# A change to a kernel

A Trainium2 kernel in raw Bass. Each change is traced through the code before it is run; then its result is given, and at the end why.

## The inputs

From the reference program:

~~~python
kernel_name = 'mk_macaron_d1_jaxref_r8_69a2a2'
_drawn_inputs = setup_inputs
def setup_inputs(seed: int=0):
    np.random.seed(seed)
    _w = jnp.asarray
    def _L0_attn_setup():
        import jax, jax.numpy as jnp
        import numpy as np
        COSINE_SIM_SCALE = 8.0
        LN_EPS = 1e-05
        HEADS = 8
        def _l2norm(t, eps=1e-12):
            return t * jax.lax.rsqrt(jnp.sum(t * t, axis=-1, keepdims=True) + eps)
        key = jax.random.key(seed)
        k1, k2, k3 = jax.random.split(key, 3)
        b, n, dim = (2, 256, 128)
        inner = 64
        return {'x': jax.random.normal(k1, (b, n, dim), dtype=jnp.float32), 'ln_w': jnp.ones((dim,), dtype=jnp.float32), 'ln_b': jnp.zeros((dim,), dtype=jnp.float32), 'w_qkv': jax.random.normal(k2, (dim, 3 * inner), dtype=jnp.float32) * 0.02, 'w_out': jax.random.normal(k3, (inner, dim), dtype=jnp.float32) * 0.02}
    _L0_attn_in = _L0_attn_setup()
    def _L0_ffn_setup():
        import jax, jax.numpy as jnp
        import numpy as np
        TEMPERATURE = 0.5
        CAPACITY_FACTOR = 1.25
        TOP_K = 1
        key = jax.random.key(seed)
        ks = jax.random.split(key, 5)
        B, S, D, H, E = (4, 256, 128, 256, 8)
        s = 0.02
        return {'x': jax.random.normal(ks[0], (B, S, D), jnp.float32), 'gate_w': jax.random.normal(ks[1], (E, D), jnp.float32) * s, 'gate_b': jnp.zeros((E,), jnp.float32), 'rms_w': jnp.ones((E,), jnp.float32), 'w1': jax.random.normal(ks[2], (E, D, H), jnp.float32) * s, 'b1': jnp.zeros((E, H), jnp.float32), 'w2': jax.random.normal(ks[3], (E, H, D), jnp.float32) * s, 'b2': jnp.zeros((E, D), jnp.float32)}
    _L0_ffn_in = _L0_ffn_setup()
    _d = {'L0_attn_x': _L0_attn_in['x'], 'L0_attn_ln_w': _L0_attn_in['ln_w'], 'L0_attn_ln_b': _L0_attn_in['ln_b'], 'L0_attn_w_qkv': _L0_attn_in['w_qkv'], 'L0_attn_w_out': _L0_attn_in['w_out'], 'L0_ffn_gate_w': _L0_ffn_in['gate_w'], 'L0_ffn_gate_b': _L0_ffn_in['gate_b'], 'L0_ffn_rms_w': _L0_ffn_in['rms_w'], 'L0_ffn_w1': _L0_ffn_in['w1'], 'L0_ffn_b1': _L0_ffn_in['b1'], 'L0_ffn_w2': _L0_ffn_in['w2'], 'L0_ffn_b2': _L0_ffn_in['b2']}
    _x0 = _d['L0_attn_x']
    _d['L0_attn_x'] = jax.random.normal(jax.random.fold_in(jax.random.key(seed), 1), (2, 1024, 128), dtype=_x0.dtype)
    del _x0
    return _d
def setup_inputs(seed=0):
    import zlib
    import numpy as np
    out = dict(_drawn_inputs(seed))
    spreads = {'L0_attn_ln_w': (1.0, 0.6),
     'L0_attn_ln_b': (0.0, 0.8),
     'L0_ffn_gate_b': (0.0, 0.8),
     'L0_ffn_rms_w': (1.0, 0.6),
     'L0_ffn_b1': (0.0, 0.1),
     'L0_ffn_b2': (0.0, 0.1)}
    factors = {'L0_attn_w_qkv': 4.813, 'L0_attn_w_out': 4.617, 'L0_ffn_gate_w': 8.0}
    for name, (base, spread) in spreads.items():
        noise = np.random.default_rng([zlib.crc32(name.encode()), seed]).standard_normal(out[name].shape)
        drawn = base * np.exp(spread * noise) if base else spread * noise
        out[name] = jnp.asarray(drawn.astype(out[name].dtype))
    for name, factor in factors.items():
        out[name] = (out[name] * factor).astype(out[name].dtype)
    return out
~~~

## The kernel

This version passes the check below. Parts that the changes do not touch are left out, as marked.

~~~python
from contextlib import ExitStack
import concourse.bass as bass
import numpy as np
from concourse import mybir
from concourse.alu_op_type import AluOpType as ALU
P = 128
BATCH, SEQ, DIM = 2, 1024, 128
TOKENS = BATCH * SEQ
TILES = TOKENS // P
GROUP_TILES = 4
GROUP = GROUP_TILES * P
GROUPS = TOKENS // GROUP
EXPERTS, HIDDEN = 8, 256
CHUNKS = EXPERTS * HIDDEN // P
# ... lines 15 to 18 left out
RING = 4
VECTOR_ROUNDS = ((1, 2, 5, 7, 11, 13, 15), (1, 3, 6, 7, 12, 13, 15))
HEADS, HEAD_DIM = 8, 8
INNER = HEADS * HEAD_DIM
QUADS = 2
ROW = 32
# ... lines 25 to 28 left out
S_SETS = 3
# ... lines 30 to 32 left out
Q_GROUPS = SEQ // GROUP
# ... lines 34 to 42 left out
BANK_H, BANK_Y, BANK_LN, BANK_YT, BANK_GATE = 0, 4, 5, 5, 7
# ... lines 44 to 48 left out
def score_items(q_group):
    full = [[(kt, 0, GROUP, 0)] for kt in range(GROUP_TILES * q_group)]
# ... lines 51 to 53 left out
def build(nc, x, ln_w, ln_b, w_qkv, w_out, gate_w, gate_b, rms_w, w1, b1, w2, b2, out):
    f32, f32r, f16 = mybir.dt.float32, mybir.dt.float32r, mybir.dt.float16
# ... lines 56 to 61 left out
    with ctx:
        def sb(name, shape, dt=f32):
            return ctx.enter_context(nc.sbuf_tensor(name, shape, dt))
        def sem(name):
            return ctx.enter_context(nc.semaphore(name))
        x_sb = sb("x_sb", [P, TILES, DIM])
        xT_hi = sb("xT_hi", [P, TOKENS], f32r)
        xT_lo = sb("xT_lo", [P, TOKENS], f32r)
        xf = sb("xf", [P, 2, GROUP])
        w_raw = sb("w_raw", [P, 2 * CHUNKS * P])
        w1_raw, w2_raw = w_raw[:, 0:CHUNKS * P], w_raw[:, CHUNKS * P:2 * CHUNKS * P]
# ... lines 73 to 76 left out
        h = sb("h", [P, RING, GROUP])
        h_hi = sb("h_hi", [P, RING, GROUP], f32r)
        h_lo = sb("h_lo", [P, RING, GROUP], f32r)
        yT = sb("yT", [P, GROUP])
# ... lines 81 to 88 left out
        ident16 = sb("ident16", [P, P], f16)
# ... lines 90 to 98 left out
        logits = sb("logits", [P, GROUP_TILES, EXPERTS])
        gate_tmp = sb("gate_tmp", [P, GROUP_TILES, EXPERTS])
        gate_ms = sb("gate_ms", [P, GROUP_TILES])
        gate_rms = sb("gate_rms", [P, GROUP_TILES])
        gate_max = sb("gate_max", [P, GROUP_TILES])
        gate_tanh = sb("gate_tanh", [P, GROUP_TILES, EXPERTS])
        gate_sum = sb("gate_sum", [P, GROUP_TILES])
        gate_half = sb("gate_half", [P, GROUP_TILES])
        sq = sb("sq", [P, GROUP_TILES, 2 * INNER])
        ss = sb("ss", [P, GROUP_TILES, 2 * HEADS])
        seed = sb("seed", [P, GROUP_TILES, 2 * HEADS], mybir.dt.int32)
        rnorm = sb("rnorm", [P, GROUP_TILES, 2 * HEADS])
        newton = sb("newton", [P, GROUP_TILES, 2 * HEADS])
        qk_raw = sb("qk_raw", [P, GROUP_TILES, 2 * INNER])
        qkn = sb("qkn", [P, 2, GROUP_TILES * HEADS, HEAD_DIM])
# ... lines 114 to 121 stand in the diff
        rden = sb("rden", [P, GROUP_TILES, 4])
        o_tok = sb("o_tok", [P, GROUP_TILES, INNER])
        o_feat = sb("o_feat", [INNER, GROUP])
        ps = ctx.enter_context(nc.psum_tensor("ps", [P, 8, GROUP], f32))
        x_in = [sem(f"x_in{g}") for g in range(GROUPS)]
        small_in, b2_in, rows_in, wqkv_in, wout_in = (sem(n) for n in ("small_in", "b2_in", "rows_in", "wqkv_in", "wout_in"))
        w1_in = [sem(f"w1_in{k}") for k in range(WEIGHT_PARTS)]
        w2_in = [sem(f"w2_in{k}") for k in range(WEIGHT_PARTS)]
        out_stored = sem("out_stored")
        const_self, const_ready = sem("const_self"), sem("const_ready")
        small_t, cols_ready = sem("small_t"), sem("cols_ready")
        w1_hi_ready, w1_ready = sem("w1_hi_ready"), sem("w1_ready")
        w2_hi_ready, w2_ready = sem("w2_hi_ready"), sem("w2_ready")
        bn_done, mv_done, var_done, rstd_done, xn_done, ln_t, xf_done = (
            [sem(f"{n}_{kind}") for kind in ("ffn", "att")]
            for n in ("bn_done", "mv_done", "var_done", "rstd_done", "xn_done", "ln_t", "xf_done"))
        hi_done, xT_ready = sem("hi_done"), sem("xT_ready")
        gate_mm, gate_logits_done, gate_self, gate_rms_done, gate_shifted, gate_tanh_done, gate_ready = (
            sem(n) for n in ("gate_mm", "gate_logits_done", "gate_self", "gate_rms_done", "gate_shifted", "gate_tanh_done",
                             "gate_ready"))
        up_done, gelu_done, h_hi_done, split_done, down_done = (
            sem(n) for n in ("up_done", "gelu_done", "h_hi_done", "split_done", "down_done"))
        y_evac, y_t, resid = sem("y_evac"), sem("y_t"), sem("resid")
# ... lines 145 to 152 stand in the diff
        steps = []
        for u, (b, qg, quad) in enumerate(units):
            items = score_items(qg)
            for k, item in enumerate(items):
                for pair in range(2):
                    steps.append(dict(unit=u, b=b, qg=qg, quad=quad, pair=pair, item=item, first=(k == 0),
                                      last=(k == len(items) - 1), local=k,
                                      diagonal=any(kt >= GROUP_TILES * qg for kt, *_ in item)))
        masks_until, n_masks = [], 0
        for st in steps:
            n_masks += len(st["item"]) if st["diagonal"] else 0
            masks_until.append(n_masks)
        quad_steps = len(steps) // 2
        quads_until_unit = [max(i for i, st in enumerate(steps) if st["unit"] == u) // 2 + 1 for u in range(len(units))]
# ... lines 167 to 170 left out
        jobs = [(u0 + 1, "rows", 0), (u0 + 2, "q_stack", LAST - 1), (u0 + 3, "k_stack", LAST - 1),
                (u1 + 1, "rows", 1), (u1 + 2, "features", 1), (u1 + 3, "project", 1),
                (u1 + 4, "ln", LAST), (u1 + 5, "qk", LAST), (u1 + 6, "v", LAST), (u2 + 4, "rows", 2),
                (u2 + 5, "q_stack", LAST), (u2 + 6, "k_stack", LAST)]
        for u in range(3, len(units) - 1):
            at = last_quad[u] + 1
            jobs.append((at, "rows", u))
# ... lines 178 to 182 left out
        jobs += [(quad_steps, "rows", u), (quad_steps, "features", u), (quad_steps, "project", u)]
        assert len({at for at, *_ in jobs}) == len(jobs) - 2
        job_number = {(kind, arg): n for n, (_, kind, arg) in enumerate(jobs)}
# ... lines 186 to 192 left out
        def rounded_until(layer, F, c):
            first, second = (len(chunks) for chunks in VECTOR_ROUNDS)
            here = sum(i <= c for i in VECTOR_ROUNDS[layer])
            return first * F + here if layer == 0 else second * F + (first - second) * GROUPS + here
        def ffn_groups(eng, layer, group):
            group(0)
            if layer == 0:
                for g in range(1, GROUPS - 1):
                    group(g)
            else:
                with eng.Fori(1, GROUPS - 1) as g:
                    group(g)
            group(GROUPS - 1)
        def schedule(layer, first, last):
# ... lines 207 to 212 stand in the diff
                done = NEWTON_OPS * p + 4 * step
                if done:
                    eng.wait_ge(newton_done, done)
                eng.tensor_tensor(newton[:, :, :], rnorm[:, :, :], rnorm[:, :, :], ALU.mult).then_inc(newton_done, 1)
                eng.wait_ge(newton_done, done + 1)
                eng.tensor_tensor(newton[:, :, :], newton[:, :, :], ss[:, :, :], ALU.mult).then_inc(newton_done, 1)
                eng.wait_ge(newton_done, done + 2)
                eng.tensor_scalar(newton[:, :, :], newton[:, :, :], -0.5, 1.5, ALU.mult, ALU.add).then_inc(newton_done, 1)
                eng.wait_ge(newton_done, done + 3)
                eng.tensor_tensor(rnorm[:, :, :], rnorm[:, :, :], newton[:, :, :], ALU.mult).then_inc(newton_done, 1)
        def low_features(eng, g):
            part = ds(g * GROUP, GROUP)
            eng.tensor_tensor(xT_lo[:, part], xf[:, FFN, :], xT_hi[:, part].bitcast(f32), ALU.subtract).then_inc(xT_ready, 1)
        def unit_vectors(eng, p):
            if p < LAST:
                eng.wait_ge(qkv_copied, p + 1)
            else:
                eng.wait_ge(job_emptied, job_number["qk", p] + 1)
# ... lines 231 to 233 left out
            for which in range(2):
                eng.tensor_tensor(
# ... lines 236 to 238 left out
                    .to_broadcast([P, GROUP_TILES, HEADS, HEAD_DIM]), ALU.mult).then_inc(qkn_done, 1)
        def high_parts():
            return ((q_stack[:, :, 0:2 * HEAD_DIM].rearrange("p h (a d) -> p h a d", a=2), 0),
                    (k_stack[:, :, :].rearrange("p h (a b d) -> p h a b d", a=2, b=2)[:, :, :, 0, :], 1))
        def twice(which):
            return qkn[:, which, :, :].unsqueeze(2).to_broadcast([P, GROUP_TILES * HEADS, 2, HEAD_DIM])
        def low_parts(eng, p):
            eng.wait_ge(hi16_done, 2 * p + 2)
            for stack, which, at in ((q_stack, 0, 2 * HEAD_DIM), (k_stack, 1, HEAD_DIM)):
                eng.tensor_tensor(stack[:, :, at:at + HEAD_DIM], qkn[:, which, :, :], stack[:, :, 0:HEAD_DIM],
# ... lines 249 to 251 left out
        def _(sp):
            w1_v = w1.rearrange("e d h -> d e h")
            w2_v = w2.rearrange("e (c p) d -> p (e c) d", p=P)
            sp.dma_start(x_sb[:, 0:4, :], x_d[:, 0:4, :]).then_inc(x_in[0], 16)
            def load_w1(k):
                sp.dma_start(w1_raw[:, PART * k:PART * k + PART].rearrange("d (e h) -> d e h", e=2),
                             w1_v[:, 2 * k:2 * k + 2, :]).then_inc(w1_in[k], 16)
            def load_w2(k):
                sp.dma_start(w2_raw[:, PART * k:PART * k + PART].rearrange("p (c d) -> p c d", c=4),
                             w2_v[:, 4 * k:4 * k + 4, :]).then_inc(w2_in[k], 16)
            load_w1(0)
            sp.dma_start(small[0:CHUNKS, :], b1.rearrange("e (c p) -> (e c) p", p=P)).then_inc(small_in, 16)
            sp.dma_start(small[CHUNKS:CHUNKS + 1, :], ln_w.unsqueeze(0)).then_inc(small_in, 16)
            sp.dma_start(small[CHUNKS + 1:CHUNKS + 2, :], ln_b.unsqueeze(0)).then_inc(small_in, 16)
            sp.dma_start(small[CHUNKS + 2:SMALL, :], gate_w).then_inc(small_in, 16)
            sp.dma_start(b2_sb[:, :], b2).then_inc(b2_in, 16)
            load_w2(0)
            load_w1(1)
            load_w2(1)
            load_w1(2)
            sp.dma_start(gate_b_row[:, :], gate_b.partition_broadcast(P)).then_inc(rows_in, 16)
            sp.dma_start(rms_w_row[:, :], rms_w.partition_broadcast(P)).then_inc(rows_in, 16)
            load_w2(2)
            load_w1(3)
            load_w2(3)
            for g in range(1, GROUPS):
# ... lines 278 to 294 stand in the diff
                    sp.wait_ge(resid, GROUP_TILES * GROUPS + t1)
                    sp.dma_start(out_d[:, t0:t1, :], x_sb[:, t0:t1, :]).then_inc(out_stored, 16)
            sp.wait_ge(out_stored, 16 * (GROUPS + 1))
        @block.tensor
        def _(pe):
            def ln_transpose(kind, n, others):
                at_start = isinstance(n, int) and n == 0 and kind == FFN
                if not at_start:
                    pe.wait_ge(xn_done[kind], GROUP_TILES * n + GROUP_TILES)
                pe.wait_ge(xf_done[kind], n)
                pe.wait_ge(xf_done[1 - kind], others)
                for i in range(GROUP_TILES):
                    if at_start:
                        pe.wait_ge(xn_done[kind], i + 1)
                    m = pe.transpose(ps[:, BANK_LN, P * i:P * i + P], xn[:, kind, i, :], ident[:, :])
                m.then_inc(ln_t[kind], 1)
            def gate_product(F):
                pe.wait_ge(xf_done[FFN], F + 1)
                pe.wait_ge(gate_logits_done, F)
                for i in range(GROUP_TILES):
                    m = pe.matmul(ps[:, BANK_GATE, EXPERTS * i:EXPERTS * i + EXPERTS], xf[:, FFN, P * i:P * i + P],
                                  cols[:, COL_GATE:COL_GATE + EXPERTS], start=True, stop=True)
                m.then_inc(gate_mm, 1)
            def up(F, c, g):
# ... lines 319 to 321 left out
                bank = ps[:, BANK_H + c % RING, :]
                w = slice(P * c, P * c + P)
                cols_g = ds(g * GROUP, GROUP)
                pe.matmul(bank, w1_hi[:, w], xT_hi[:, cols_g], start=True, stop=False)
                pe.matmul(bank, w1_hi[:, w], xT_lo[:, cols_g], start=False, stop=False)
                pe.matmul(bank, w1_lo[:, w], xT_hi[:, cols_g], start=False, stop=True).then_inc(up_done, 1)
            def down(F, c):
                pe.wait_ge(split_done, CHUNKS * F + c + 1)
                if isinstance(F, int) and F == 0 and c % 4 == 0:
                    pe.wait_ge(w2_ready, c // 4 + 1)
                w = slice(P * c, P * c + P)
                y = ps[:, BANK_Y, :]
# ... lines 334 to 336 left out
            def y_transposes(F, bank=BANK_YT, ln_groups=GROUPS, att_groups=LAST):
                pe.wait_ge(y_evac, F + 1)
                if bank == BANK_LN:
# ... lines 340 to 344 left out
                for i in range(GROUP_TILES):
                    m = pe.transpose(ps[:, bank, P * i:P * i + P], yT[:, P * i:P * i + P], ident[:, :])
                m.then_inc(y_t, 1)
            def ffn_group(layer, g):
# ... lines 349 to 353 left out
                for c in range(CHUNKS):
                    if c:
                        down(F, c)
                    if c + LAG < CHUNKS:
                        if layer == 0 and g == 0 and (c + LAG) % 4 == 0:
                            pe.wait_ge(w1_ready, (c + LAG) // 4 + 1)
# ... lines 360 to 365 left out
                        if layer or not first:
                            pe.wait_ge(y_evac, F)
                        down(F, 0)
                        if not first:
                            y_transposes(F - 1, ln_groups=F + 1, att_groups=g - 1 if operands else LAST)
                    if layer == 1 and first and c in (2, 4, 6):
                        fill(len(jobs) - 4 + c // 2)
                    if c == at["gate_product"]:
                        if operands and g >= 3:
                            pe.wait_ge(kT_done, g - 2)
                        if operands and g >= 2:
                            pe.wait_ge(qkv_copied, g - 1)
                        if layer == 1 and first:
                            pe.wait_ge(job_emptied, len(jobs))
# ... lines 380 to 386 stand in the diff
                        if layer or not first:
                            pe.wait_ge(resid, GROUP_TILES * F)
                        ln_transpose(FFN, F + 1, max(g - 1, 0) if layer == 0 else LAST)
                    if operands and g >= 2 and c == at["qk_transpose"]:
                        stack_transposes(g - 2)
                    if operands and g >= 1 and c == at["att_transpose"]:
                        pe.wait_ge(resid, GROUP_TILES * F)
                        ln_transpose(ATT, g - 1, min(g + 2, GROUPS))
                    if operands and g >= 1 and c == at["att_qkv"]:
                        qkv_products(g - 1)
            def qkv_products(p):
                if p == 0:
                    pe.wait_ge(wqkv_in, 16)
                pe.wait_ge(xf_done[ATT], p + 1)
                if p == LAST - 1:
                    pe.wait_ge(qT_done, p)
                else:
                    pe.wait_ge(gate_logits_done, p + 2)
                    pe.wait_ge(qT_done, p)
                    pe.wait_ge(kT_done, p)
                for i in range(GROUP_TILES):
                    m = pe.matmul(ps[:, qkv_banks(p)[i // 2], 192 * (i % 2):192 * (i % 2) + 192], xf[:, ATT, P * i:P * i + P],
                                  wqkv_sb[:, :], start=True, stop=True)
                m.then_inc(qkv_mm, 1)
            def transpose_stack(stack, bank):
                dst = ps[:, bank, :].bitcast(f16)
                for quad in range(QUADS):
                    for i in range(GROUP_TILES):
                        src = stack[:, HEADS * i + 4 * quad:HEADS * i + 4 * quad + 4, :].rearrange("p h r -> p (h r)")
                        m = pe.transpose(dst[:, GROUP * quad + P * i:GROUP * quad + P * i + P], src, ident16[:, :])
                return m
            def stack_transposes(p):
                pe.wait_ge(stack_done, 2 * p + 2)
                pe.wait_ge(qkv_copied, p + 1)
                pe.wait_ge(gate_logits_done, p + 3)
                pe.wait_ge(qT_done, p)
                pe.wait_ge(kT_done, p)
                transpose_stack(q_stack, BANK_QT)
                transpose_stack(k_stack, BANK_KT).then_inc(stack_t, 1)
            def scores(s):
# ... lines 427 to 440 stand in the diff
                st = steps[s]
                bank = output_bank(st["unit"])
                if st["first"] and st["unit"] == 0:
                    pe.wait_ge(kT_done, LAST - 1)
                if st["first"] and st["unit"] == 1:
                    pe.wait_ge(resid, GROUP_TILES * GROUPS)
                if st["first"] and st["unit"] > 1:
                    pe.wait_ge(job_emptied, sum(at < k for at, *_ in jobs))
                if st["diagonal"]:
                    pe.wait_ge(mask_done, masks_until[s + 1])
                else:
                    pe.wait_ge(exp_done, s + 2)
                for n, (kt, q0, width, at) in enumerate(st["item"]):
                    for j in range(4):
                        m = pe.matmul(ps[ROW * j:ROW * j + ROW, bank, q0:q0 + width],
                                      v_ones[:, SEQ // P * st["b"] + kt, 4 * st["quad"] + j, :],
                                      probs[:, (s + j // 2) % P_SLOTS, j % 2, at:at + width],
                                      start=(st["first"] and n == 0), stop=(st["last"] and n == len(st["item"]) - 1))
                m.then_inc(pv_done, 1)
            def fill(n):
                _, kind, arg = jobs[n]
                bank = ps[:, job_bank(n), :]
                if n:
                    pe.wait_ge(job_emptied, n)
                tiles = [slice(P * i, P * i + P) for i in range(GROUP_TILES)]
                if kind in ("q_stack", "k_stack"):
                    pe.wait_ge(stack_done, 2 * arg + 2)
                    m = transpose_stack(q_stack if kind == "q_stack" else k_stack, job_bank(n))
                elif kind in ("ln", "ffn_ln"):
                    norm = ATT if kind == "ln" else FFN
                    pe.wait_ge(xn_done[norm], GROUP_TILES * (LAST + 1 if kind == "ln" else GROUPS + 1))
                    for i, tile in enumerate(tiles):
                        m = pe.transpose(bank[:, tile], xn[:, norm, i, :], ident[:, :])
                elif kind == "qk":
                    for tile in tiles:
                        m = pe.matmul(bank[:, tile], xf[:, ATT, tile], wqkv_sb[:, 0:2 * INNER], start=True, stop=True)
                elif kind == "v":
                    for i, tile in enumerate(tiles):
                        m = pe.matmul(bank[:, INNER * i:INNER * i + INNER], xf[:, ATT, tile],
                                      wqkv_sb[:, 2 * INNER:3 * INNER], start=True, stop=True)
                elif kind == "rows":
                    pe.wait_ge(o_copied, arg + 1)
                    for tile in tiles:
                        m = pe.transpose(bank[:, tile], oT[:, tile], ident[:, :])
                elif kind == "features":
                    for i, tile in enumerate(tiles):
                        m = pe.transpose(bank[0:INNER, tile], o_tok[:, i, :], ident[:, :])
                elif kind == "project":
                    for tile in tiles:
                        m = pe.matmul(bank[:, tile], o_feat[:, tile], wout_sb[:, :], start=True, stop=True)
                m.then_inc(job_filled, 1)
            pe.wait_ge(const_self, 1)
            for _ in range(WARM_UP):
                pe.matmul(ps[:, BANK_H + RING - 1, 0:P], ones[:, :], ones[:, :], start=True, stop=True)
            pe.wait_ge(const_ready, 1)
            pe.wait_ge(small_in, 64)
            pe.transpose(ps[:, BANK_GATE, 0:SMALL], small[:, :], ident[0:SMALL, 0:SMALL])
            pe.wait_ge(b2_in, 16)
            pe.matmul(ps[:, BANK_GATE, COL_B2:COL_B2 + 1], b2_sb[:, :], ones[0:EXPERTS, 0:1],
                      start=True, stop=True).then_inc(small_t, 1)
            ln_transpose(FFN, 0, 0)
            pe.wait_ge(xT_ready, 1)
            pe.wait_ge(w1_ready, 1)
            for c in range(LAG):
                up(0, c, 0)
            ffn_groups(nc.tensor, 0, lambda g: ffn_group(0, g))
            pe.wait_ge(qT_done, 2)
            pe.wait_ge(wout_in, 16)
            next_job = 0
            for k in range(quad_steps + PV_LAG):
                if k < quad_steps:
# ... lines 512 to 520 stand in the diff
                        if s < S_SETS:
                            if s == 1:
                                pe.wait_ge(gelu_done, CHUNKS * GROUPS)
                            else:
                                pe.wait_ge(qkv_copied, LAST)
                                pe.wait_ge(y_evac, GROUPS)
                                pe.wait_ge(xf_done[FFN], GROUPS)
                        scores(s)
                    if k == 0:
                        y_transposes(LAST, BANK_YT_LAST)
                if k >= PV_LAG:
                    if k == quad_steps + PV_LAG - 1:
                        pe.wait_ge(xT_ready, GROUPS + 1)
                        for c in range(LAG):
                            pe.wait_ge(exp_done, len(steps) - 2 + c // 2 + 1)
# ... lines 536 to 541 left out
            for half, bank in enumerate((BANK_YT, BANK_YT_LAST)):
# ... lines 543 to 545 left out
                for i in halves[half]:
                    m = pe.transpose(ps[:, bank, P * i:P * i + P], yT[:, P * i:P * i + P], ident[:, :])
                m.then_inc(y_t, 1)
        @block.scalar
        def _(act):
            def ffn_features(layer, F, g):
# ... lines 552 to 554 left out
                nc.scalar.activation(xf[:, FFN, :], ps[:, BANK_LN, :], ACT.Copy).then_inc(xf_done[FFN], 1)
                act.wait_ge(xf_done[FFN], F + 1)
                nc.scalar.activation(xT_hi[:, ds(g * GROUP, GROUP)], xf[:, FFN, :], ACT.Copy).then_inc(hi_done, 1)
            def affine_features(p):
                act.wait_ge(ln_t[ATT], p + 1)
                act.wait_ge(qkv_mm, p)
                nc.scalar.activation(xf[:, ATT, :], ps[:, BANK_LN, :], ACT.Identity, bias=cols[:, COL_LNB:COL_LNB + 1],
                                     scale=cols[:, COL_LNW:COL_LNW + 1]).then_inc(xf_done[ATT], 1)
            def qkv_halves(p):
                return [(half, ps[:, qkv_banks(p)[half], 0:384].rearrange("p (t c) -> p t c", t=2)) for half in range(2)]
            def square_qk(p):
                act.wait_ge(qkv_mm, p + 1)
                act.wait_ge(seed_done, SEED_OPS * p)
                for half, qkv in qkv_halves(p):
                    nc.scalar.activation(sq[:, 2 * half:2 * half + 2, :], qkv[:, :, 0:2 * INNER], ACT.Square).then_inc(sq_done, 1)
            def copy_qkv(p):
                act.wait_ge(qkn_done, 2 * p)
                for half, qkv in qkv_halves(p):
                    nc.scalar.activation(qk_raw[:, 2 * half:2 * half + 2, :], qkv[:, :, 0:2 * INNER], ACT.Copy)
                if p == 0:
                    act.wait_ge(const_ready, 3)
                for half, qkv in qkv_halves(p):
                    last = nc.scalar.activation(v_ones[:, 4 * p + 2 * half:4 * p + 2 * half + 2, :, 0:HEAD_DIM],
                                                qkv[:, :, 2 * INNER:3 * INNER].rearrange("p t (h d) -> p t h d", h=HEADS),
                                                ACT.Copy)
# ... lines 580 to 589 stand in the diff
                act.wait_ge(qkn_done, 2 * p + 2)
                if p:
                    act.wait_ge(stack_t, p)
                for dst, which in high_parts():
                    nc.scalar.activation(dst, twice(which), ACT.Copy).then_inc(hi16_done, 1)
            def gate_tanh_of(F):
                act.wait_ge(gate_shifted, F + 1)
                nc.scalar.activation(gate_tanh[:, :, :], gate_tmp[:, :, :], ACT.Tanh, scale=-1.0).then_inc(gate_tanh_done, 1)
            def gelu(layer, F, c):
                n = CHUNKS * F + c
                act.wait_ge(up_done, n + 1)
                slot = c % RING
                bias = cols[:, COL_B1 + c:COL_B1 + c + 1]
                if not (isinstance(n, int) and n < RING):
                    act.wait_ge(split_done, n - RING + 1)
                    act.wait_ge(down_done, n - RING + 1)
                first = nc.scalar.activation(h[:, slot, :], ps[:, BANK_H + slot, :], ACT.Gelu, bias=bias)
                if not vector_rounds(layer, c):
                    nc.scalar.activation(h_hi[:, slot, :], ps[:, BANK_H + slot, :], ACT.Gelu, bias=bias).then_inc(gelu_done, 1)
                else:
                    first.then_inc(gelu_done, 1)
            def exp_scores(s):
# ... lines 612 to 614 left out
                width = sum(w for _, _, w, _ in steps[s]["item"])
                bank = 2 * (s % S_SETS)
                nc.scalar.activation(probs[:, s % P_SLOTS, :, 0:width], ps[:, bank:bank + 2, 0:width], ACT.Exp,
                                     scale=SCALE).then_inc(exp_done, 1)
            def evacuate_y(F):
# ... lines 620 to 623 left out
                width = GROUP // 2 if at_end else GROUP
                for q0 in range(0, GROUP, width):
                    nc.scalar.activation(yT[:, q0:q0 + width], ps[:, BANK_Y, q0:q0 + width], ACT.Identity,
# ... lines 627 to 663 left out
            def weight_hi(k):
                part = slice(PART * k, PART * k + PART)
                act.wait_ge(w2_in[k], 16)
                nc.scalar.activation(w2_hi[:, part], w2_raw[:, part], ACT.Copy).then_inc(w2_hi_ready, 1)
            act.wait_ge(const_self, 3)
# ... lines 669 to 671 left out
            nc.scalar.activation(xT_hi[:, 0:GROUP], ps[:, BANK_LN, :], ACT.Copy).then_inc(hi_done, 1)
            act.wait_ge(xT_ready, 1)
            nc.scalar.activation(xf[:, FFN, :], ps[:, BANK_LN, :], ACT.Copy).then_inc(xf_done[FFN], 1)
# ... lines 675 to 685 left out
        def _(dve):
# ... lines 687 to 707 left out
            def gate_logits(F):
                dve.wait_ge(gate_mm, F + 1)
                dve.tensor_tensor(logits[:, :, :], ps[:, BANK_GATE, 0:GROUP_TILES * EXPERTS].rearrange("p (t e) -> p t e", e=EXPERTS),
# ... lines 711 to 748 left out
            def residual(F, g, tiles=range(GROUP_TILES), bank=BANK_YT, transposed=1):
                dve.wait_ge(y_t, F + transposed)
                dve.wait_ge(gate_ready, 5 * F + 5)
                for i in tiles:
                    xi = x_tile(g, i)
                    dve.scalar_tensor_tensor(xi, ps[:, bank, P * i:P * i + P], gate_half[:, i:i + 1], xi,
                                             ALU.mult, ALU.add).then_inc(resid, 1)
            def square_sums(p):
# ... lines 757 to 759 left out
                dve.tensor_reduce(ss[:, :, :].rearrange("p t h -> p (t h)"),
                                  sq[:, :, :].rearrange("p t (h d) -> p (t h) d", d=HEAD_DIM), AX.X, ALU.add).then_inc(seed_done, 1)
# ... lines 762 to 773 left out
            def own_squares(p):
                dve.wait_ge(job_emptied, job_number["qk", p] + 1)
                dve.tensor_tensor(sq[:, :, :], qk_raw[:, :, :], qk_raw[:, :, :], ALU.mult).then_inc(sq_done, 2)
            def stacks(p):
                dve.wait_ge(qkn_done, 2 * p + 2)
                if p == LAST:
                    dve.wait_ge(job_filled, job_number["k_stack", p - 1] + 1)
# ... lines 781 to 785 left out
            def copy_q(p):
                dve.wait_ge(stack_t, p + 1)
                dve.tensor_copy(qT[:, :, GROUP * p:GROUP * p + GROUP],
                                ps[:, BANK_QT, :].bitcast(f16).rearrange("p (a q) -> p a q", a=QUADS)).then_inc(qT_done, 1)
            def ffn_group(layer, g):
# ... lines 791 to 795 left out
                for c in range(CHUNKS):
# ... lines 797 to 839 left out
                    if layer == 1 and first:
# ... lines 841 to 844 left out
                        if c == 7:
                            dve.wait_ge(job_emptied, len(jobs))
# ... lines 847 to 858 left out
            def weight_parts(k):
                part = slice(PART * k, PART * k + PART)
                dve.wait_ge(w1_in[k], 16)
                dve.tensor_copy(w1_hi[:, part], w1_raw[:, part]).then_inc(w1_hi_ready, 1)
                dve.wait_ge(w1_hi_ready, k + 1)
                dve.tensor_tensor(w1_lo[:, part], w1_raw[:, part], w1_hi[:, part].bitcast(f32),
                                  ALU.subtract).then_inc(w1_ready, 1)
            def copy_o(u):
                dve.wait_ge(pv_done, quads_until_unit[u])
                if u:
                    dve.wait_ge(job_filled, job_number["rows", u - 1] + 1)
                dve.tensor_copy(oT[:, :], ps[:, output_bank(u), :]).then_inc(o_copied, 1)
            def empty(n):
                _, kind, arg = jobs[n]
                bank = ps[:, job_bank(n), :]
                dve.wait_ge(job_filled, n + 1)
                if kind == "q_stack":
# ... lines 876 to 884 stand in the diff
                                      ALU.mult, ALU.add).then_inc(job_emptied, 1)
                elif kind == "qk":
                    dve.wait_ge(qkn_done, 2 * arg)
                    dve.tensor_copy(qk_raw[:, :, :].rearrange("p t c -> p (t c)"), bank).then_inc(job_emptied, 1)
                elif kind == "v":
                    dve.tensor_copy(v_ones[:, 4 * arg:4 * arg + 4, :, 0:HEAD_DIM],
                                    bank[:, 0:GROUP_TILES * INNER].rearrange("p (t h d) -> p t h d", t=GROUP_TILES, h=HEADS)
                                    ).then_inc(job_emptied, 1)
                elif kind == "ffn_ln":
                    dve.wait_ge(gate_mm, GROUPS)
                    dve.tensor_copy(xf[:, FFN, :], bank).then_inc(xf_done[FFN], 1)
                    dve.wait_ge(xf_done[FFN], GROUPS + 1)
                    dve.tensor_copy(xT_hi[:, 0:GROUP], bank).then_inc(job_emptied, 1)
                elif kind == "rows":
                    quad = units[arg][2]
                    rows = bank.rearrange("p (t h r) -> p t h r", t=GROUP_TILES, h=4)
                    dve.reciprocal(rden[:, :, :], rows[:, :, :, HEAD_DIM]).then_inc(rden_done, 1)
                    dve.wait_ge(rden_done, arg + 1)
                    dve.tensor_tensor(o_tok[:, :, 4 * HEAD_DIM * quad:4 * HEAD_DIM * (quad + 1)].rearrange("p t (h d) -> p t h d", h=4),
                                      rows[:, :, :, 0:HEAD_DIM],
                                      rden[:, :, :].unsqueeze(3).to_broadcast([P, GROUP_TILES, 4, HEAD_DIM]),
                                      ALU.mult).then_inc(job_emptied, 1)
                elif kind == "features":
                    dve.tensor_copy(o_feat[:, :], bank[0:INNER, :]).then_inc(job_emptied, 1)
                elif kind == "project":
# ... lines 910 to 915 stand in the diff
            normalise(FFN, 0, 0)
            dve.wait_ge(small_t, 1)
            dve.tensor_copy(cols[:, :], ps[:, BANK_GATE, 0:SMALL + 1]).then_inc(cols_ready, 1)
            dve.wait_ge(hi_done, 1)
            dve.tensor_tensor(xT_lo[:, 0:GROUP], ps[:, BANK_LN, :], xT_hi[:, 0:GROUP].bitcast(f32),
                              ALU.subtract).then_inc(xT_ready, 1)
            weight_parts(1)
            weight_parts(2)
            for c in range(LAG):
                split(0, 0, c)
            ffn_groups(nc.vector, 0, lambda g: ffn_group(0, g))
            residual(LAST, LAST, bank=BANK_YT_LAST)
            dve.wait_ge(resid, GROUP_TILES * GROUPS)
            stats(ATT, LAST, range(GROUP_TILES))
# ... lines 930 to 934 left out
            for n, (_, kind, arg) in enumerate(jobs[:-3]):
                if kind == "ffn_ln":
                    normalise(FFN, GROUPS, 0)
                if kind == "rows":
                    copy_o(arg)
                empty(n)
                if (kind, arg) == ("rows", 0):
# ... lines 942 to 949 left out
                if (kind, arg) == ("project", 1):
                    dve.wait_ge(job_emptied, n + 1)
                    first_stats(GROUPS)
                if kind == "ffn_ln":
                    dve.wait_ge(job_emptied, n + 1)
                    low_features(dve, 0)
            dve.wait_ge(job_emptied, len(jobs) - 3)
# ... lines 957 to 962 left out
        def _(pool):
# ... lines 964 to 990 left out
                    inverse_lengths(pool, g - 2)
                gate_root(F)
                if layer == 0 and g >= 2:
                    unit_vectors(pool, g - 2)
                if layer == 0 and g >= 1:
                    ln_twice(g - 1)
                if layer == 0 and g >= 2:
                    low_parts(pool, g - 2)
                if not last:
                    pool.wait_ge(hi_done, F + 2 - layer)
                    low_features(pool, g + 1)
            pool.memset(ones[:, :], 1.0).then_inc(const_self, 1)
            pool.memset(neg_half[:, :], -0.5).then_inc(const_self, 1)
            pool.memset(ln_eps[:, :], LN_EPS).then_inc(const_self, 1)
# ... lines 1005 to 1010 stand in the diff
                pool.wait_ge(w2_hi_ready, k + 1)
                pool.tensor_tensor(w2_lo[:, part], w2_raw[:, part], w2_hi[:, part].bitcast(f32),
                                   ALU.subtract).then_inc(w2_ready, 1)
# ... lines 1014 to 1031 stand in the diff
                pool.wait_ge(exp_done, s + 1)
                for _, _, _, at in st["item"]:
                    region = probs[:, s % P_SLOTS, :, at:at + P]
                    pool.affine_select(region, region, [[0, 2], [1, P]], ALU.is_ge, 0.0, base=0,
                                       channel_multiplier=-1).then_inc(mask_done, 1)
                if s == 3:
                    ln_twice(LAST)
                if s == 2 * last_quad[3] + 1:
                    ln_once(GROUPS)
            ffn_groups(nc.gpsimd, 1, lambda g: ffn_group(1, g))
_INPUTS = ["L0_attn_x", "L0_attn_ln_w", "L0_attn_ln_b", "L0_attn_w_qkv", "L0_attn_w_out", "L0_ffn_gate_w", "L0_ffn_gate_b",
           "L0_ffn_rms_w", "L0_ffn_w1", "L0_ffn_b1", "L0_ffn_w2", "L0_ffn_b2"]
def kernel(**inputs):
    import concourse.bacc as bacc
    from concourse.bass_utils import run_bass_kernel_spmd
# ... lines 1047 to 1052 left out
    out = nc.dram_tensor("out_x", (BATCH, SEQ, DIM), mybir.dt.float32, kind="ExternalOutput").ap()
    build(nc, *args, out)
    return run_bass_kernel_spmd(nc, [arrays], core_ids=[0]).results[0]["out_x"]
~~~

## The check

Each version is built for the chip and then run in the instruction-level simulator with its race detector on. The run must end, and the outputs must be finite and agree with the reference within bounds. A version can fail by a data race, a semaphore race, a deadlock, NaN or inf, wrong values, a read of memory that it has not written, or a refusal by the build. The simulator fills memory that was never written with NaN and refuses most reads of bytes that still belong to an earlier tile.

## Change 1, to the kernel above

~~~diff
--- before.py
+++ after.py
@@ -114,8 +114,7 @@
         q_stack = sb("q_stack", [P, GROUP_TILES * HEADS, ROW], f16)
         k_stack = sb("k_stack", [P, GROUP_TILES * HEADS, ROW], f16)
         qT = sb("qT", [P, QUADS, TOKENS], f16)
-        kT = sb("kT", [P, QUADS, GROUP], f16)
-        kT_wide = [w_raw[:, :].bitcast(f16).rearrange("p (j t) -> p j t", j=4), sb("kT_wide1", [P, 4, TOKENS], f16)]
+        kT = sb("kT", [P, QUADS, TOKENS], f16)
         v_ones = sb("v_ones", [P, TILES, HEADS, ROW])
         probs = sb("probs", [P, P_SLOTS, 2, GROUP])
         oT = sb("oT", [P, GROUP])
@@ -145,8 +144,8 @@
         qkv_mm, qkv_copied, sq_done, seed_done, newton_done, qkn_done, hi16_done, stack_done, stack_t, qT_done, kT_done = (
             sem(n) for n in ("qkv_mm", "qkv_copied", "sq_done", "seed_done", "newton_done", "qkn_done", "hi16_done",
                              "stack_done", "stack_t", "qT_done", "kT_done"))
-        k_spread = [[sem(f"k_spread{p}_{quad}") for quad in range(QUADS)] for p in range(GROUPS)]
         scores_done, exp_done, mask_done, pv_done = (sem(n) for n in ("scores_done", "exp_done", "mask_done", "pv_done"))
+        v_zero = sem("v_zero")
         o_copied, rden_done = sem("o_copied"), sem("rden_done")
         job_filled, job_emptied = sem("job_filled"), sem("job_emptied")
         units = [(b, qg, quad) for b in range(BATCH) for qg in range(Q_GROUPS) for quad in range(QUADS)]
@@ -207,6 +206,8 @@
             return AT_LAST if layer == 0 and last else AT_FIRST if layer == 1 and first else AT
         def qkv_banks(p):
             return (BANK_LN, BANK_QT) if p == LAST - 1 else (BANK_QT, BANK_KT)
+        def stack_words(stack):
+            return stack[:, :, :].rearrange("p h r -> p (h r)").bitcast(f32)
         def inverse_lengths(eng, p):
             eng.wait_ge(seed_done, SEED_OPS * p + SEED_OPS)
             for step in range(3):
@@ -278,17 +279,6 @@
                 sp.dma_start(x_sb[:, 4 * g:4 * g + 4, :], x_d[:, 4 * g:4 * g + 4, :]).then_inc(x_in[g], 16)
             sp.dma_start(wqkv_sb[:, :], w_qkv).then_inc(wqkv_in, 16)
             sp.dma_start(wout_sb[:, :], w_out).then_inc(wout_in, 16)
-            for p in range(GROUPS):
-                sp.wait_ge(const_ready, 4)
-                if p < GROUPS // 2:
-                    sp.wait_ge(kT_done, p + 1)
-                else:
-                    sp.wait_ge(job_emptied, job_number["k_stack", p] + 1)
-                for quad in range(QUADS):
-                    for j in range(4):
-                        rows = slice(ROW * j, ROW * j + ROW)
-                        sp.dma_start(kT_wide[quad][rows, j, GROUP * p:GROUP * p + GROUP],
-                                     kT[rows, quad, :]).then_inc(k_spread[p][quad], 16)
             for g in range(GROUPS):
                 for tiles in (halves if g == LAST else (range(GROUP_TILES),)):
                     t0, t1 = 4 * g + tiles[0], 4 * g + tiles[-1] + 1
@@ -380,7 +370,7 @@
                         gate_product(F)
                     if operands and last and c == at["first_scores"]:
                         pe.wait_ge(qT_done, 1)
-                        pe.wait_ge(k_spread[0][0], 64)
+                        pe.wait_ge(kT_done, 1)
                         pe.wait_ge(gelu_done, CHUNKS * GROUPS - 2)
                         scores(0)
                     if c == at["ln_transpose"] and not last:
@@ -427,14 +417,14 @@
                 st = steps[s]
                 if s >= S_SETS:
                     pe.wait_ge(exp_done, s - S_SETS + 1)
-                for hd in range(2):
-                    j = 2 * st["pair"] + hd
-                    bank = 2 * (s % S_SETS) + hd
-                    for kt, q0, width, at in st["item"]:
-                        k0 = SEQ * st["b"] + P * kt
-                        qc = SEQ * st["b"] + GROUP * st["qg"] + q0
-                        m = pe.matmul(ps[:, bank, at:at + width], kT_wide[st["quad"]][:, j, k0:k0 + P],
-                                      qT[:, st["quad"], qc:qc + width], start=True, stop=True)
+                for kt, q0, width, at in st["item"]:
+                    k0 = SEQ * st["b"] + P * kt
+                    qc = SEQ * st["b"] + GROUP * st["qg"] + q0
+                    for hd in range(2):
+                        j = 2 * st["pair"] + hd
+                        rows = slice(ROW * j, ROW * j + ROW)
+                        m = pe.matmul(ps[:, 2 * (s % S_SETS) + hd, at:at + width], kT[rows, st["quad"], k0:k0 + P],
+                                      qT[rows, st["quad"], qc:qc + width], start=True, stop=True)
                 m.then_inc(scores_done, 1)
             def pv(k):
                 s = 2 * k
@@ -512,9 +502,10 @@
                     st = steps[2 * k]
                     if st["first"]:
                         p = Q_GROUPS * st["b"] + st["qg"]
-                        pe.wait_ge(k_spread[p][st["quad"]], 64)
-                        if st["b"]:
-                            pe.wait_ge(job_emptied, job_number["q_stack", p] + 1)
+                        if p < GROUPS // 2:
+                            pe.wait_ge(kT_done, p + 1)
+                        else:
+                            pe.wait_ge(job_emptied, job_number["k_stack", p] + 1)
                     for s in (2 * k, 2 * k + 1):
                         if s == 0:
                             continue
@@ -580,10 +571,7 @@
                 last.then_inc(qkv_copied, 1)
             def copy_k(p):
                 act.wait_ge(stack_t, p + 1)
-                if p:
-                    for spread in k_spread[p - 1]:
-                        act.wait_ge(spread, 64)
-                nc.scalar.activation(kT[:, :, :],
+                nc.scalar.activation(kT[:, :, GROUP * p:GROUP * p + GROUP],
                                      ps[:, BANK_KT, :].bitcast(f16).rearrange("p (a q) -> p a q", a=QUADS),
                                      ACT.Copy).then_inc(kT_done, 1)
             def high_stacks(p):
@@ -876,9 +864,7 @@
                     dve.tensor_copy(qT[:, :, GROUP * arg:GROUP * arg + GROUP],
                                     bank.bitcast(f16).rearrange("p (a q) -> p a q", a=QUADS)).then_inc(job_emptied, 1)
                 elif kind == "k_stack":
-                    for spread in k_spread[arg - 1]:
-                        dve.wait_ge(spread, 64)
-                    dve.tensor_copy(kT[:, :, :], bank.bitcast(f16).rearrange("p (a q) -> p a q", a=QUADS)).then_inc(job_emptied, 1)
+                    dve.tensor_copy(kT[:, :, GROUP * arg:GROUP * arg + GROUP], bank.bitcast(f16).rearrange("p (a q) -> p a q", a=QUADS)).then_inc(job_emptied, 1)
                 elif kind == "ln":
                     dve.wait_ge(qkv_mm, LAST)
                     dve.tensor_scalar(xf[:, ATT, :], bank, cols[:, COL_LNW:COL_LNW + 1], cols[:, COL_LNB:COL_LNB + 1],
@@ -910,6 +896,7 @@
                     t0 = SEQ // P * units[arg][0] + GROUP_TILES * units[arg][1]
                     xi = x_sb[:, t0:t0 + GROUP_TILES, :].rearrange("p t d -> p (t d)")
                     dve.tensor_tensor(xi, bank, xi, ALU.add).then_inc(job_emptied, 1)
+            dve.memset(v_ones[:, 0:TILES // 2, :, HEAD_DIM + 1:ROW].rearrange("p t h r -> p (t h) r"), 0.0).then_inc(v_zero, 1)
             dve.wait_ge(x_in[0], 16)
             first_stats(0)
             weight_parts(0)
@@ -1005,6 +992,10 @@
             pool.wait_ge(const_self, 3)
             pool.affine_select(ident[:, :], ones[:, :], [[1, P]], ALU.is_equal, 0.0, base=0,
                                channel_multiplier=-1).then_inc(const_ready, 1)
+            pool.memset(stack_words(q_stack), 0.0).then_inc(const_self, 1)
+            pool.memset(stack_words(k_stack), 0.0).then_inc(const_self, 1)
+            pool.memset(v_ones[:, :, :, HEAD_DIM:HEAD_DIM + 1].rearrange("p t h r -> p (t h) r"), 1.0).then_inc(const_self, 1)
+            pool.memset(v_ones[:, TILES // 2:TILES, :, HEAD_DIM + 1:ROW].rearrange("p t h r -> p (t h) r"), 0.0).then_inc(const_self, 1)
             ln_once(0)
             for k in range(4):
                 part = slice(PART * k, PART * k + PART)
@@ -1014,18 +1005,8 @@
             ffn_group(0, 0)
             pool.wait_ge(const_ready, 1)
             pool.tensor_copy(ident16[:, :], ident[:, :]).then_inc(const_ready, 1)
-            pool.memset(v_ones[:, :, :, :].rearrange("p t h r -> p (t h r)"), 0.0).then_inc(const_self, 1)
-            pool.memset(q_stack[:, :, :].rearrange("p h r -> p (h r)"), 0.0).then_inc(const_self, 1)
-            pool.memset(k_stack[:, :, :].rearrange("p h r -> p (h r)"), 0.0).then_inc(const_self, 1)
-            pool.wait_ge(w1_ready, 4)
-            pool.wait_ge(w2_ready, 4)
-            pool.memset(w_raw[:, :], 0.0).then_inc(const_self, 1)
-            pool.wait_ge(const_self, 7)
-            pool.memset(v_ones[:, :, :, HEAD_DIM:HEAD_DIM + 1].rearrange("p t h r -> p (t h) r"), 1.0).then_inc(const_ready, 1)
             for g in range(1, GROUPS):
                 ffn_group(0, g)
-                if g == 1:
-                    pool.memset(kT_wide[1].rearrange("p j t -> p (j t)"), 0.0).then_inc(const_ready, 1)
             for s, st in enumerate(steps):
                 if not st["diagonal"]:
                     continue
~~~

### Trace

1. The hunks, in order.
   - Buffers: `kT` grows from `[P, QUADS, GROUP]` to `[P, QUADS, TOKENS]` in f16. `kT_wide` (an f16 view of `w_raw` plus `kT_wide1`) goes.
   - Semaphores: `k_spread` goes, `v_zero` comes.
   - New helper `stack_words`, an f32 view of `q_stack`/`k_stack`.
   - SP: the loop of spreading DMAs goes, with its waits on `const_ready` 4, `kT_done` and `job_emptied`.
   - PE `first_scores`: the wait on `k_spread[0][0]` becomes `kT_done` 1.
   - PE `scores`: K=32 row slices of `kT` and `qT`, with the head loop innermost.
   - PE quad loop: waits on `kT_done` or `job_emptied` in place of `k_spread`.
   - ACT `copy_k`: `k_spread` waits go, destination is a slice at `GROUP * p`.
   - DVE `k_stack` job: the same change.
   - DVE: new memset of `v_ones` tiles 0 to 7, columns 9 to 31, incrementing `v_zero`.
   - Pool: four early memsets that increment `const_self`.
   - Pool: five later memsets go, with the waits on `w1_ready` 4, `w2_ready` 4 and `const_self` 7, and with the two increments of `const_ready` that sat on them.

2. Space. Per partition, `kT` goes from 2*512*2 = 2048 bytes to 2*2048*2 = 8192, and `kT_wide1` frees 4*2048*2 = 16384. The total falls by 10240 bytes, so the allocation is not at risk.

3. Do the new score matmuls keep legal row tiles? `rows` starts at 32*j, at partitions 0, 32, 64 or 96, in both `kT` and `qT`, so operands agree. For s=0: pair 0, j=0 writes bank 0 and j=1 writes bank 1. For s=1: j=2 writes bank 2 and j=3 bank 3. The Trainium skill's PSUM page says that different row tiles must not write one bank at the same time; within a step each head keeps its own bank, and bank reuse at s+3 stands behind `pe.wait_ge(exp_done, s - S_SETS + 1)`. Repeated items of one step in one bank use one row tile. Nothing collides here. The zeroes in the old widened K served full-K products; four 32-row head slices give the same dot products.

4. Are `kT` columns written before the reads? With GROUPS=4 and LAST=3, p=0 and p=1 come from ACT `copy_k`, with `kT_done` 1 and 2, and p=2 and p=3 from DVE jobs. The scores for query group p read columns up to GROUP*(p+1). For p=2 the wait is `job_number["k_stack", 2] + 1`. The dropped `q_stack` wait: job ("q_stack", 2) stands before ("k_stack", 2) in the time order, and `job_emptied` is counted along the job order, so the higher count covers it. For p=1, `pe.wait_ge(qT_done, 2)` before the quad loop covers `qT`. Overwriting is gone, since each p has its own columns; the lost `k_spread` waits protected the reuse of a single `kT`, which no longer happens.

5. New memsets, operands. `stack_words` takes a contiguous 32*32 f16 row, 2048 bytes, as 512 f32 words; Pool writes SBUF only. The DVE memset covers tiles 0..7, columns 9..31; Pool covers column 8 of all tiles and columns 9..31 of tiles 8..15; ACT and DVE copy columns 0..7. The bytes are disjoint, and all 32 columns have a writer.

6. `const_self`. Pool's first three increments take it to 3, then `pool.wait_ge(const_self, 3)` precedes the four new ones, so it ends at 7. The printed waits are 1 on PE, 3 on ACT and 3 on Pool. The later increments cannot stand in for the first three.

7. `v_zero` and ordering to `pv`. No printed line waits on `v_zero`. On the way to `pv`, DVE's later work comes after the memset in its queue, and a consumer can be reached through its semaphores, but issue order alone is not completion. That question matters only if `pv` is reached.

8. `const_ready`, counted before the change. Pool increments: `ident` affine_select gives 1, `ident16` copy gives 2, `v_ones` column of ones gives 3, and the `kT_wide[1]` memset at g == 1 gives 4. The old waits agree: SP waited for 4, ACT for 3, Pool for 1, PE for 1.

9. `const_ready`, counted after. The affine_select gives 1. The copy `pool.tensor_copy(ident16[:, :], ident[:, :]).then_inc(const_ready, 1)` gives 2. The ones memset now reads `.then_inc(const_self, 1)`, and the `kT_wide[1]` memset is deleted. The final value from the printed lines is 2.

10. Which waits remain on it? SP's 4 is removed. Is ACT's 3 removed? `copy_qkv` holds
    `if p == 0:` / `act.wait_ge(const_ready, 3)`.
    The ACT hunk begins at line 580 with `last.then_inc(qkv_copied, 1)`, below this wait. The hunk before ends at 521 with net offset -9, and 580 - 9 = 571 is the new start in the header, so the lines between, this wait included, are unaltered. The wait for 3 stands.

11. Could an unseen line give a third increment? The old numbering, with SP at 4 and ACT at 3 for the ones column, is filled exactly by four printed Pool increments. A hidden one would not be added by this diff, and the old code's waits need none.

12. Is the wait reached, and what hangs? Layer 0 runs unrolled in Python, so p is an integer and p == 0 is met once. Some of the ACT call sites are left out, but PE waits `pe.wait_ge(qkv_copied, g - 1)` for g = 2, the value 1, and only `copy_qkv(0)` gives that. ACT stops at `const_ready` 3 with the value at 2. `qkv_copied` stays 0. Pool's `unit_vectors(pool, 0)` waits `qkv_copied` 1, PE waits at the gate product of group 2, and ACT never issues its later GELUs. No engine left running increments `const_ready`.

13. Anything earlier? Among the accesses before that point are the constants, layer normalisation, weights and the first FFN groups. The early memsets touch `q_stack`, `k_stack` and `v_ones`, whose first other users (`high_stacks`, the `v_ones` copy itself) all stand behind the blocked wait or behind `qkv_copied`. The deleted `w_raw` memset removes a writer rather than adding one.

14. Weighing. The open point on `v_zero` lies in `pv`, which cannot be reached. The unmet wait `act.wait_ge(const_ready, 3)` against a ceiling of 2 holds on every schedule and comes first. The forecast is that the run stops with ACT, Pool and PE waiting on each other.

Verdict before the run: it deadlocks (chance of passing: 4 in 100).

### Result

The version deadlocked.

~~~text
DeadlockException: Deadlock detected!
simulate(): machine quiescent with 8 timeline(s) still parked — deadlock:
  The program has branches, so an instruction said to be still to come may never run.
  Core 0: ACT is stuck at I-2215 (Activation, kernel.py:568): const_ready (Sem119) is 2 and must be >= 3. Everything found on this core that adds to it has run; PL I-4255 (TensorCopy, kernel.py:1007) is the last in program order.
  Core 0: PL is stuck at I-4271 (TensorTensor, kernel.py:954): mv_done_ffn (Sem128) is 12 and must be >= 16. DVE I-3267 (BNStatsAggregate, kernel.py:685) would add 1, but comes 6 instructions after I-3258, where DVE is stuck; 15 more instructions would add to it.
  Core 0: PE is stuck at I-482 (EventSemaphore, just before kernel.py:305): qkv_copied (Sem158) is 0 and must be >= 1. ACT I-2216 (Activation, kernel.py:568) would add 1, but comes 1 instruction after I-2215, where ACT is stuck; 2 more instructions would add to it.
  Core 0: SP is stuck at I-74 (DMACopy, kernel.py:286): resid (Sem156) is 8 and must be >= 20. DVE I-3378 (TensorScalarPtr, kernel.py:742) would add 1, but comes 78 instructions after I-3258, where DVE is stuck; 19 more instructions would add to it.
  Core 0: DVE is stuck at I-3258 (EventSemaphore, just before kernel.py:733): gelu_done (Sem150) is 37 and must be >= 38. ACT I-2220 (Activation, kernel.py:594) would add 1, but comes 3 instructions after I-2215, where ACT is stuck; 74 more instructions would add to it.
~~~

## Trying a fix

Steps 9, 10 and 12 found this: I-2215 is held in `copy_qkv(0)` by `const_ready` 2 against 3. A repair must carry `ident16`, Pool's four memsets and DVE's memset to PE in some way; the one tried here takes `const_ready` 2, `const_self` 7 and `v_zero` 1 through `qkv_copied`.

~~~diff
--- before.py
+++ after.py
@@ -564,5 +564,7 @@
                     nc.scalar.activation(qk_raw[:, 2 * half:2 * half + 2, :], qkv[:, :, 0:2 * INNER], ACT.Copy)
                 if p == 0:
-                    act.wait_ge(const_ready, 3)
+                    act.wait_ge(const_ready, 2)
+                    act.wait_ge(const_self, 7)
+                    act.wait_ge(v_zero, 1)
                 for half, qkv in qkv_halves(p):
                     last = nc.scalar.activation(v_ones[:, 4 * p + 2 * half:4 * p + 2 * half + 2, :, 0:HEAD_DIM],
~~~

All three counts are reachable: Pool supplies `const_ready` 2 and `const_self` 7 by the end of its group 0, and DVE supplies `v_zero` 1 first in its queue. ACT then increments `qkv_copied` behind them, so the stack transposes and `pv` are ordered after every constant. The waits form no cycle. The remaining risk is a second fault in the new score matmuls or in left-out lines, which this run never reached. Chance of passing: 87 in 100.

The patched version passed the check.

The run confirms that all three counts are reached and that nothing else fails in this check; the patched version was not run on a chip. The patch cures the fault and gives up no part of the change. It does not show that a repair "must carry `ident16`" by its own count: PE's `stack_transposes` waits on `stack_done`, likely raised by later Pool work. "by the end of its group 0" is false for `const_ready` 2: that copy follows `ffn_group(0, 0)`. A wait on `v_zero` before `pv` would also do.

## Why change 1 failed

A wait above the sum of all increments can never pass; the code's count and the message both give that rule here. A chip would hang as well; the Trainium skill lists an unsatisfiable semaphore wait as a cause of hangs.

Before the change, Pool waited for `pool.wait_ge(const_self, 7)` ahead of the ones memset. ACT's wait on that memset therefore ordered the zero fills of `v_ones` and both stacks before ACT wrote there. The count of 3 also included the increment of the `ident16` copy.

The trace in hindsight. The forecast was right, and by the real cause. Steps 9 and 10 decided it: the ceiling of 2 against the surviving wait for 3.

False:
- Step 1, "five later memsets go": six go (`v_ones` zeros, `q_stack`, `k_stack`, `w_raw`, `v_ones` ones, `kT_wide[1]`).
- Step 10, "ends at 521": `-512,9` ends at 520; the offset of -9 is right.
- Step 14, "ACT, Pool and PE waiting on each other": ACT waits for an increment that no engine has left to give, PE waits on ACT, and Pool waits on DVE at `mv_done_ffn`.
- Step 12, where it names Pool's `qkv_copied` wait in `unit_vectors(pool, 0)` among the places that hang: the message shows Pool stuck before it.

Step 12 leaned on unprinted ACT call sites; the message confirms that the wait is reached. Step 7's open `v_zero` point was not run in the failing version; the patched version waits for it.

To carry over. When a change deletes instructions that increment a semaphore, or moves their increments to another semaphore, add up every remaining increment of the old semaphore and compare the total with each wait left on it, including waits outside the edited hunks.
